# A change to a kernel

A Trainium2 kernel in raw Bass. Each change is traced through the code before it is run; then its result is given, and at the end why.

## The inputs

The reference program's inputs, by name, type and shape:

~~~text
x: float32 [32, 128, 128]
cond_256: float32 [32, 32]
L0_cond_Wq: float32 [128, 128]
L0_cond_Wk: float32 [128, 128]
L0_cond_Wv: float32 [128, 128]
L0_cond_Wo: float32 [128, 128]
L0_cond_g1w: float32 [128, 32]
L0_cond_g1b: float32 [128]
L0_cond_b1w: float32 [128, 32]
L0_cond_b1b: float32 [128]
L0_cond_g2w: float32 [128, 32]
L0_cond_g2b: float32 [128]
L0_cond_b2w: float32 [128, 32]
L0_cond_b2b: float32 [128]
L0_cond_gate_w: float32 [512, 128]
L0_cond_hid_w: float32 [512, 128]
L0_cond_out_w: float32 [128, 512]
~~~

## The kernel

This version passes the check below.

~~~python
from contextlib import ExitStack
import concourse.bass as bass
from concourse import mybir
ALU = mybir.AluOpType
ACT = mybir.ActivationFunctionType
AX = mybir.AxisListType
F32 = mybir.dt.float32
F32R = mybir.dt.float32r
BF16 = mybir.dt.bfloat16
EPS = 1e-6
def bass_cond_transformer_block(
    nc: bass.Bass,
    x: bass.AP,
    cond: bass.AP,
    mod_w: bass.AP,
    mod_b: bass.AP,
    attn_w: bass.AP,
    ffn_in_w: bass.AP,
    ffn_out_w: bass.AP,
    out: bass.AP,
):
    L, B, D = x.shape
    DT = cond.shape[0]
    H = 16
    DH = D // H
    HC = ffn_out_w.shape[1]
    NB = 4
    G = B // NB
    W = NB * L
    HALVES = 2
    HH = H // HALVES
    HQ = 4
    BEATS = 2 * NB
    BW = HALVES * HQ * L
    WIN = 2
    PB = NB // WIN
    PW = PB * L
    PIECES = WIN * HC
    VW = 32
    VROW = HH * VW + DH
    DEN = HALVES * DH
    PARTS = 3
    Q_PART = [0, 0, 0, 1, 1, 2]
    K_PART = [0, 1, 2, 0, 1, 0]
    NBUF = 3
    VBUF = 2
    PBUF = 3
    MB = NB // 2
    MROWS = H * MB
    HALF_ROWS = 64
    RAW_ROWS = 62
    SHIFT = RAW_ROWS
    STK = 16 * 2 * len(Q_PART)
    SCALE = float(DH) ** -0.5
    assert D == 128 and L == 128 and W == 512 and B % (2 * NB) == 0 and H * DH == D and HC == 4
    MEAN, INV1, SCALE1, XT1, HI1 = -30, -28, -26, -23, -15
    VALUE, KEY, QUERY = -7, -14, -13
    STACK = -12
    RAW, MAXT = -7, -3
    PV = 1
    OT, TR2, NORM, TRO, WO, X1, INV2, XT2, HI2, RESID = 2, 2, 2, 3, 3, 4, 5, 6, 7, 6
    FFN, OUT, FINAL, WSTEP = 10, 15, 17, HC + 1
    LAST = BEATS * (G - 1) + FINAL + WSTEP
    SPREAD = BEATS * G + RAW + 1 - FFN
    ctx = ExitStack()
    with ctx:
        def sb(name, shape, dt=F32):
            return ctx.enter_context(nc.sbuf_tensor(name, shape, dt))
        def bank(name, width=512):
            return ctx.enter_context(nc.psum_tensor(name, [128, width], F32))
        def sem(name):
            return ctx.enter_context(nc.semaphore(name))
        cond_s = sb("cond_s", [DT, B])
        mod_w_s = sb("mod_w_s", [DT, 4, D])
        mod_b_s = sb("mod_b_s", [D, 4])
        attn_w_s = sb("attn_w_s", [D, 4, D])
        ffn_in_s = sb("ffn_in_s", [D, 2, HC * 128])
        ffn_out_s = sb("ffn_out_s", [128, HC, D])
        qk_hi = sb("qk_hi", [D, 2, D], F32R)
        qk_lo = sb("qk_lo", [D, 2, D], F32R)
        ffn_hi = sb("ffn_hi", [D, 2, HC * 128], F32R)
        ffn_lo = sb("ffn_lo", [D, 2, HC * 128], F32R)
        mod = sb("mod", [D, 4, B])
        ident = sb("ident", [128, 128])
        mhalf = sb("mhalf", [128, NB])
        zero = sb("zero", [128, 1])
        ones = sb("ones", [H * NB, L], BF16)
        x_s = sb("x_s", [L, B * D])
        sqx = sb("sqx", [L, NB, D])
        sq1 = sb("sq1", [L, NB])
        ms1 = sb("ms1", [L, NB])
        inv1 = sb("inv1", [L, NB])
        xs1 = sb("xs1", [L, 2, NB, D])
        xn1 = sb("xn1", [D, 3, NB, L])
        xn1_hi = sb("xn1_hi", [D, W], F32R)
        xn1_lo = sb("xn1_lo", [D, W], F32R)
        qp = sb("qp", [D, 2, PARTS, W], BF16)
        kp = sb("kp", [D, 2, PARTS, W], BF16)
        q_rest = sb("q_rest", [D, W])
        k_rest = sb("k_rest", [D, W])
        qs = [sb(f"qs{u}", [128, HH, W], BF16) for u in range(NBUF)]
        ks = [sb(f"ks{u}", [128, HH, W], BF16) for u in range(NBUF)]
        va = [sb(f"va{u}", [L, NB, HALVES * VROW]) for u in range(VBUF)]
        nmax = [sb(f"nmax{u}", [L, 2 * 128]) for u in range(2)]
        shift = sb("shift", [MROWS, 2, 2, L], BF16)
        p_s = sb("p_s", [L, PBUF, BW])
        ot_s = sb("ot_s", [128, 2, 2 * L])
        rden = sb("rden", [L, H])
        o_s = sb("o_s", [L, D])
        oT_s = sb("oT_s", [D, L])
        x1 = sb("x1", [L, NB, D])
        sqx1 = sb("sqx1", [L, NB, D])
        ms2 = sb("ms2", [L, NB])
        inv2 = sb("inv2", [L, NB])
        xs2 = sb("xs2", [L, NB, D])
        xn2 = sb("xn2", [D, NB, L])
        xn2_hi = sb("xn2_hi", [D, NB, L], F32R)
        xn2_lo = sb("xn2_lo", [D, NB, L], F32R)
        th = sb("th", [128, 2, PW])
        gated = sb("gated", [128, PW])
        hT = sb("hT", [128, PIECES, PW])
        resid = sb("resid", [L, 2, NB, D])
        score = bank("score", BW)
        raw = bank("raw", BW)
        pv = bank("pv")
        tok = bank("tok")
        ffn = bank("ffn")
        proj = bank("proj")
        s_x = [sem("s_xin0"), sem("s_xin1")]
        s_xrest = sem("s_xrest")
        s_modw, s_modb, s_attnw = sem("s_modw"), sem("s_modb"), sem("s_attnw")
        s_ffnin, s_ffnout = sem("s_ffnin"), sem("s_ffnout")
        s_stack = [sem(f"s_stack{u}") for u in range(NBUF)]
        s_shiftrow = [[sem(f"s_shiftrow{u}{b}") for b in range(NB)] for u in range(NBUF)]
        s_out = sem("s_out")
        s_ident0, s_ident, s_mhalf, s_nmax0, s_ones, s_table = (sem("s_ident0"), sem("s_ident"), sem("s_mhalf"),
                                                                sem("s_nmax0"), sem("s_ones"), sem("s_table"))
        s_zero = sem("s_zero")
        s_va0 = [sem(f"s_va0{u}") for u in range(VBUF)]
        s_onerows = [sem(f"s_onerows{u}") for u in range(NBUF)]
        s_zeroq, s_zerok = [sem(f"s_zeroq{u}") for u in range(NBUF)], [sem(f"s_zerok{u}") for u in range(NBUF)]
        s_modp, s_mod, s_whi, s_wlo = sem("s_modp"), sem("s_mod"), sem("s_whi"), sem("s_wlo")
        s_sq1 = sem("s_sq1")
        s_ms1, s_inv1, s_xs1, s_xt1, s_xn1, s_hi1, s_lo1 = (sem("s_ms1"), sem("s_inv1"), sem("s_xs1"), sem("s_xt1"),
                                                            sem("s_xn1"), sem("s_hi1"), sem("s_lo1"))
        s_v, s_va = sem("s_v"), sem("s_va")
        s_q, s_qhi, s_qrest, s_qmid, s_qlo = sem("s_q"), sem("s_qhi"), sem("s_qrest"), sem("s_qmid"), sem("s_qlo")
        s_k, s_khi, s_krest, s_kmid, s_klo = sem("s_k"), sem("s_khi"), sem("s_krest"), sem("s_kmid"), sem("s_klo")
        s_raw, s_max, s_maxT, s_shi, s_slo = sem("s_raw"), sem("s_max"), sem("s_maxT"), sem("s_shi"), sem("s_slo")
        s_score, s_exp, s_pv, s_ot, s_tr2, s_rden = (sem("s_score"), sem("s_exp"), sem("s_pv"), sem("s_ot"),
                                                     sem("s_tr2"), sem("s_rden"))
        s_o, s_oTp, s_oT, s_wo, s_x1 = sem("s_o"), sem("s_oTp"), sem("s_oT"), sem("s_wo"), sem("s_x1")
        s_ms2, s_inv2, s_xs2, s_xt2, s_xn2, s_hi2, s_lo2 = (sem("s_ms2"), sem("s_inv2"), sem("s_xs2"), sem("s_xt2"),
                                                            sem("s_xn2"), sem("s_hi2"), sem("s_lo2"))
        s_up, s_tanh, s_gated, s_h, s_y, s_resid, s_fin = (sem("s_up"), sem("s_tanh"), sem("s_gated"), sem("s_h"),
                                                           sem("s_y"), sem("s_resid"), sem("s_fin"))
        def buf(g):
            return g % NBUF
        def stacked(g):
            return STK * (g // NBUF + 1)
        def shifted(g):
            return 32 * (g // NBUF + 1)
        def vbuf(g):
            return g % VBUF
        def tile_rows(e, n):
            return slice(HALF_ROWS * e, HALF_ROWS * e + n)
        def batch_cols(t):
            return slice((t // 2) * L, (t // 2) * L + L)
        def pair_cols(e, j):
            return slice((e * HQ + j) * L, (e * HQ + j + 1) * L)
        def due(T, first, n=1, every=1, since=0, floor=None):
            out = []
            for g in range(since, G):
                for i in range(n):
                    at = BEATS * g + first + every * i
                    if T == (at if floor is None else max(at, floor)):
                        out.append((g, i))
            return out
        def early(g):
            return g == 2
        def xt1_dst(g, b):
            if g < 2:
                return (score[:, 0:L], score[:, 512:512 + L], raw[:, 0:L], raw[:, 512:512 + L])[b]
            return (tok, ffn)[b % 2][:, 0:L] if early(g) else score[:, (b % 2) * 512:(b % 2) * 512 + L]
        def raw_dst(g, t):
            return score if g == 0 and t % 2 and t < BEATS - 1 else raw
        def key_dst(g):
            return pv if g == 1 else proj
        def query_dst(g):
            return (ffn, tok, proj)[min(g, 2)]
        def ffn_dst(n):
            return ffn[:] if n < SPREAD else (raw[:, 0:512], raw[:, 512:1024], ffn[:])[(n - SPREAD) % 3]
        def out_dst(g, w):
            return score[:, 0:512] if g == G - 1 and w == WIN - 1 else proj[:]
        def scores_in(T):
            return T if 0 <= T < BEATS * G else None
        def window_cols(g, w):
            return bass.ds(g * W + w * PB * D, PB * D)
        block = ctx.enter_context(nc.Block())
        @block.sync
        def _(sp):
            def stack_rows(g, dst, parts, part_of, part, ready):
                sp.wait_ge(ready, g + 1)
                for r in range(len(part_of)):
                    if part_of[r] == part:
                        sp.dma_start(dst[buf(g)][r::DH, :, :].rearrange("p h w -> p (h w)"),
                                     parts[:, g % 2, part, :]).then_inc(s_stack[buf(g)], 16)
            def shift_rows(g, half):
                for b in range(MB):
                    for i, ready in enumerate((s_shi, s_slo)):
                        sp.wait_ge(ready, 2 * g + half + 1)
                        sp.dma_start(qs[buf(g)][SHIFT + i::HALF_ROWS, :, (MB * half + b) * L:(MB * half + b + 1) * L],
                                     shift[H * b:H * (b + 1), half, i, :]).then_inc(
                                         s_shiftrow[buf(g)][MB * half + b], 16)
            def store(g, w):
                sp.wait_ge(s_fin, WIN * g + w + 1)
                sp.dma_start(out.rearrange("l b d -> l (b d)")[:, window_cols(g, w)],
                             x_s[:, window_cols(g, w)]).then_inc(s_out, 16)
            def stack(g):
                if g >= NBUF:
                    sp.wait_ge(s_score, BEATS * (g - NBUF + 1))
                else:
                    sp.wait_ge(s_zeroq[g], 1)
                    sp.wait_ge(s_zerok[g], 1)
                    sp.wait_ge(s_ones, 1)
                    for i in range(2):
                        sp.dma_start(ks[g][SHIFT + i::HALF_ROWS, :, :].rearrange("p h w -> p (h w)"),
                                     ones[:]).then_inc(s_onerows[g], 16)
                stack_rows(g, ks, kp, K_PART, 0, s_khi)
                if g == 0:
                    stack_rows(g, ks, kp, K_PART, 1, s_kmid)
                    stack_rows(g, ks, kp, K_PART, 2, s_klo)
                    stack_rows(g, qs, qp, Q_PART, 1, s_qmid)
                else:
                    stack_rows(g, qs, qp, Q_PART, 0, s_qhi)
                    stack_rows(g, ks, kp, K_PART, 1, s_kmid)
                    stack_rows(g, ks, kp, K_PART, 2, s_klo)
                    stack_rows(g, qs, qp, Q_PART, 1, s_qmid)
                stack_rows(g, qs, qp, Q_PART, 2, s_qlo)
            x_cols = x.rearrange("l b d -> l (b d)")
            sp.dma_start(x_s[:, 0:W], x_cols[:, 0:W]).then_inc(s_x[0], 16)
            sp.dma_start(mod_b_s[:], mod_b).then_inc(s_modb, 16)
            sp.dma_start(x_s[:, W:2 * W], x_cols[:, W:2 * W]).then_inc(s_x[1], 16)
            sp.dma_start(attn_w_s[:], attn_w).then_inc(s_attnw, 16)
            sp.dma_start(ffn_in_s[:], ffn_in_w).then_inc(s_ffnin, 16)
            sp.dma_start(ffn_out_s[:], ffn_out_w).then_inc(s_ffnout, 16)
            sp.dma_start(x_s[:, 2 * W:], x_cols[:, 2 * W:]).then_inc(s_xrest, 16)
            stack(0)
            stack(1)
            shift_rows(0, 0)
            for T in range(LAST + 1):
                for g, w in due(T, FINAL, WIN, WSTEP):
                    store(g, w)
                for g, half in due(T, MAXT, 2, HQ):
                    shift_rows(g, half)
                for g, _ in due(T, STACK, since=2):
                    stack(g)
            sp.wait_ge(s_out, 16 * WIN * G)
        @block.tensor
        def _(pe):
            def split_product(dst, w_hi, w_lo, v_hi, v_lo):
                pe.matmul(dst, w_hi, v_hi, start=True, stop=False)
                pe.matmul(dst, w_hi, v_lo, start=False, stop=False)
                return pe.matmul(dst, w_lo, v_hi, start=False, stop=True)
            def a_transpose(g, b, T=None):
                pe.wait_ge(s_xs1, g + 1)
                if T is not None:
                    if scores_in(T) is not None:
                        pe.wait_ge(s_exp, T + 1)
                elif g == 1:
                    pe.wait_ge(s_xn1, b + 1)
                elif early(g):
                    pe.wait_ge(s_xn1, NB * g + max(b - 1, 0))
                    pe.wait_ge(s_qrest, 2)
                pe.transpose(xt1_dst(g, b), xs1[:, g % 2, b, :], ident[:]).then_inc(s_xt1, 1)
            def a_values(g):
                pe.wait_ge(s_xn1, NB * (g + 1))
                if g == 0:
                    pe.wait_ge(s_attnw, 16)
                    pe.wait_ge(s_krest, 1)
                elif g == 1:
                    pe.wait_ge(s_va, 1)
                else:
                    pe.wait_ge(s_qrest, g + 1)
                if g >= 3:
                    pe.wait_ge(s_fin, WIN * (g - 3) + 1)
                for b in range(NB):
                    mm = pe.matmul(proj[:, b * L:(b + 1) * L], xn1[:, g % 3, b, :], attn_w_s[:, 2, :],
                                   start=True, stop=True)
                mm.then_inc(s_v, 1)
            def a_key(g):
                pe.wait_ge(s_lo1, 2 * (g + 1))
                if g == 0:
                    pe.wait_ge(s_wlo, 1)
                elif g > 1:
                    pe.wait_ge(s_va, g)
                split_product(key_dst(g)[:], qk_hi[:, 1, :], qk_lo[:, 1, :], xn1_hi[:], xn1_lo[:]).then_inc(s_k, 1)
            def a_query(g):
                if g == 1:
                    pe.wait_ge(s_mod, 4)
                elif g > 1:
                    pe.wait_ge(s_krest, g + 1)
                split_product(query_dst(g)[:], qk_hi[:, 0, :], qk_lo[:, 0, :], xn1_hi[:], xn1_lo[:]).then_inc(s_q, 1)
            def b_raw(g, t):
                if t == 0:
                    pe.wait_ge(s_stack[buf(g)], stacked(g))
                if g == 0:
                    if t == 0:
                        pe.wait_ge(s_xn1, 2 * NB)
                    if t == BEATS - 1:
                        pe.wait_ge(s_max, t)
                    elif t >= 2:
                        pe.wait_ge(s_max, t - 1)
                else:
                    pe.wait_ge(s_max, BEATS * g + t)
                for j in range(HQ):
                    for e in range(HALVES):
                        h8 = HQ * (t % 2) + j
                        mm = pe.matmul(raw_dst(g, t)[:, pair_cols(e, j)],
                                       qs[buf(g)][tile_rows(e, RAW_ROWS), h8, batch_cols(t)],
                                       ks[buf(g)][tile_rows(e, RAW_ROWS), h8, batch_cols(t)], start=True, stop=True)
                mm.then_inc(s_raw, 1)
            def b_maxT(g, half):
                pe.wait_ge(s_max, BEATS * g + HQ * (half + 1))
                if g == 0 and half == 0:
                    pe.wait_ge(s_nmax0, 2)
                    pe.wait_ge(s_krest, 2)
                pe.transpose(pv[:, 3 * L:4 * L], nmax[g % 2][:, half * 128:half * 128 + 128],
                             ident[:]).then_inc(s_maxT, 1)
            def c_score(g, t):
                if t % 2 == 0:
                    pe.wait_ge(s_shiftrow[buf(g)][t // 2], shifted(g))
                if t == 0 and g < NBUF:
                    pe.wait_ge(s_onerows[g], 32)
                if g == 0 and t == 0:
                    pe.wait_ge(s_max, BEATS - 2)
                for f, b in due(BEATS * g + t - 1, XT1, NB, 2, since=3):
                    pe.wait_ge(s_xn1, NB * f + b + 1)
                if BEATS * g + t > 0:
                    pe.wait_ge(s_exp, BEATS * g + t)
                for j in range(HQ):
                    for e in range(HALVES):
                        h8 = HQ * (t % 2) + j
                        mm = pe.matmul(score[:, pair_cols(e, j)],
                                       ks[buf(g)][tile_rows(e, HALF_ROWS), h8, batch_cols(t)],
                                       qs[buf(g)][tile_rows(e, HALF_ROWS), h8, batch_cols(t)], start=True, stop=True)
                mm.then_inc(s_score, 1)
            def c_pv(g, t, T):
                if t == 0:
                    pe.wait_ge(s_va, g + 1)
                pe.wait_ge(s_exp, BEATS * g + t + 1)
                for f, i in due(T - 1, XT2, NB, 2):
                    pe.wait_ge(s_xn2, NB * f + i + 1)
                for f, half in due(T - 1, MAXT, 2, HQ):
                    pe.wait_ge(s_slo, 2 * f + half + 1)
                for e in range(HALVES):
                    for j in range(HQ):
                        at = e * HH * VW + (HQ * (t % 2) + j) * VW
                        mm = pe.matmul(pv[VW * j:VW * j + VW, (t % 2) * L:(t % 2 + 1) * L],
                                       va[vbuf(g)][:, t // 2, at:at + VW], p_s[:, (BEATS * g + t) % PBUF, pair_cols(e, j)],
                                       start=(e == 0), stop=(e == HALVES - 1))
                mm.then_inc(s_pv, 1)
            def c_tr2(g, i):
                pe.wait_ge(s_ot, NB * g + i + 1)
                if NB * g + i > 0:
                    pe.wait_ge(s_x1, NB * g + i)
                for r in range(2):
                    mm = pe.transpose(tok[:, r * L:(r + 1) * L], ot_s[:, i % 2, r * L:(r + 1) * L], ident[:])
                mm.then_inc(s_tr2, 1)
            def c_tro(g, i):
                pe.wait_ge(s_o, NB * g + i + 1)
                pe.transpose(tok[:, 2 * L:3 * L], o_s[:], ident[:]).then_inc(s_oTp, 1)
            def c_wo(g, i):
                pe.wait_ge(s_oT, NB * g + i + 1)
                pe.matmul(tok[:, 3 * L:4 * L], oT_s[:], attn_w_s[:, 3, :], start=True, stop=True).then_inc(s_wo, 1)
            def d_xt2(g, i, T):
                pe.wait_ge(s_xs2, NB * g + i + 1)
                if g == G - 1 and i > 0:
                    pe.wait_ge(s_xn2, NB * g + i)
                for f, n in due(T, OT, NB, 2):
                    pe.wait_ge(s_ot, NB * f + n + 1)
                pe.transpose(pv[:, 2 * L:3 * L], xs2[:, i, :], ident[:]).then_inc(s_xt2, 1)
            def d_gate_up(g, p):
                w, ch = divmod(p, HC)
                if g == 0 and p == 0:
                    pe.wait_ge(s_wlo, 2)
                if ch == 0:
                    pe.wait_ge(s_lo2, NB * g + PB * (w + 1))
                n = PIECES * g + p
                if 0 < n < SPREAD:
                    pe.wait_ge(s_h, n)
                elif SPREAD <= n < SPREAD + 2:
                    pe.wait_ge(s_max, BEATS * G)
                elif n >= SPREAD + 2:
                    pe.wait_ge(s_h, n - 2)
                cs = slice(ch * 128, ch * 128 + 128)
                hi, lo = (x[:, PB * w:PB * (w + 1), :].rearrange("d b l -> d (b l)") for x in (xn2_hi, xn2_lo))
                split_product(ffn_dst(n)[:, 0:PW], ffn_hi[:, 0, cs], ffn_lo[:, 0, cs], hi, lo)
                split_product(ffn_dst(n)[:, PW:2 * PW], ffn_hi[:, 1, cs], ffn_lo[:, 1, cs], hi, lo).then_inc(s_up, 1)
            def d_out(g, w, half):
                if g == 0 and w == 0 and half == 0:
                    pe.wait_ge(s_ffnout, 16)
                if half == 0:
                    pe.wait_ge(s_qrest, min(g + 4 + w, G))
                    pe.wait_ge(s_va, min(g + 3 + w, G))
                    if g == G - 1 and w == WIN - 1:
                        pe.wait_ge(s_exp, BEATS * G)
                    elif g + w > 0:
                        pe.wait_ge(s_fin, WIN * g + w)
                pe.wait_ge(s_h, PIECES * g + HC * w + 2 * half + 2)
                for ch in (2 * half, 2 * half + 1):
                    for b in range(PB):
                        mm = pe.matmul(out_dst(g, w)[:, b * D:(b + 1) * D], hT[:, HC * w + ch, b * L:(b + 1) * L],
                                       ffn_out_s[:, ch, :], start=(ch == 0 and b == 0), stop=(ch == HC - 1),
                                       skip_group_check=True)
                mm.then_inc(s_y, 1)
            def unread_products(n):
                for _ in range(n):
                    pe.matmul(proj[:, 0:2 * D], qk_hi[:, 1, :], qk_hi[:].rearrange("d n e -> d (n e)"), start=True, stop=True)
            pe.wait_ge(s_modw, 32)
            for i in range(4):
                mm = pe.matmul(tok[:, i * B:(i + 1) * B], mod_w_s[:, i, :], cond_s[:], start=True, stop=True)
            mm.then_inc(s_modp, 1)
            pe.wait_ge(s_mod, 4)
            pe.wait_ge(s_ident, 1)
            for b in range(NB):
                a_transpose(0, b)
            a_key(0)
            a_query(0)
            for b in range(NB):
                a_transpose(1, b)
            pe.wait_ge(s_krest, 1)
            unread_products(24)
            a_key(1)
            a_query(1)
            b_raw(0, 0)
            b_raw(0, 1)
            unread_products(4)
            b_raw(0, 2)
            unread_products(4)
            b_raw(0, 3)
            unread_products(4)
            b_raw(0, 4)
            b_maxT(0, 0)
            b_raw(0, 5)
            a_transpose(2, 0)
            a_transpose(2, 1)
            a_values(0)
            a_transpose(2, 2)
            b_raw(0, 6)
            a_transpose(2, 3)
            for T in range(LAST + 1):
                for g, t in due(T, 0, BEATS):
                    c_score(g, t)
                for g, t in due(T, RAW, BEATS):
                    b_raw(g, t)
                for g, t in due(T, PV, BEATS):
                    c_pv(g, t, T)
                for g, i in due(T, TRO, NB, 2):
                    c_tro(g, i)
                for g, p in due(T, FFN, PIECES):
                    d_gate_up(g, p)
                for g, half in due(T, MAXT, 2, HQ):
                    b_maxT(g, half)
                for g, b in due(T, XT1, NB, 2, since=3):
                    a_transpose(g, b, T)
                for w in range(WIN):
                    for g, half in due(T, OUT + WSTEP * w, 2):
                        d_out(g, w, half)
                for g, i in due(T, WO, NB, 2):
                    c_wo(g, i)
                for g, i in due(T, XT2, NB, 2):
                    d_xt2(g, i, T)
                for g, i in due(T, TR2, NB, 2):
                    c_tr2(g, i)
                for g, _ in due(T, VALUE, since=1):
                    a_values(g)
                for g, _ in due(T, KEY, since=2):
                    a_key(g)
                for g, _ in due(T, QUERY, since=2):
                    a_query(g)
        @block.scalar
        def _(act):
            def a_mean(g):
                act.wait_ge(s_xrest, 16)
                act.wait_ge(s_inv1, g)
                for b in range(NB):
                    act.activation(sqx[:, b, :], x_s[:, bass.ds(g * W + b * D, D)], ACT.Square, scale=float(D) ** -0.5,
                                   accum_out=sq1[:, b:b + 1]).then_inc(s_sq1, 1)
            def a_norm(g, b):
                act.wait_ge(s_xt1, NB * g + b + 1)
                if b == 0 and g >= 3:
                    act.wait_ge(s_v, g - 2)
                    act.wait_ge(s_lo1, 2 * (g - 2))
                act.activation(xn1[:, g % 3, b, :], xt1_dst(g, b), ACT.Identity,
                               scale=mod[:, 0, bass.ds(g * NB + b, 1)],
                               bias=mod[:, 1, bass.ds(g * NB + b, 1)]).then_inc(s_xn1, 1)
            def a_values(g):
                act.wait_ge(s_v, g + 1)
                if g < VBUF:
                    act.wait_ge(s_va0[g], 3)
                else:
                    act.wait_ge(s_pv, BEATS * (g - VBUF + 1))
                heads = va[vbuf(g)][:].rearrange("l b (e q) -> l (b e) q", e=HALVES)[:, :, 0:HH * VW]
                act.activation(heads.rearrange("l n (h v) -> l n h v", v=VW)[:, :, :, 0:DH],
                               proj[:].rearrange("l (n h d) -> l n h d", h=HH, d=DH), ACT.Copy).then_inc(s_va, 1)
            def a_high(g, ready, src, dst, done):
                act.wait_ge(ready, g + 1)
                if g > 1:
                    act.wait_ge(s_stack[buf(g - 2)], stacked(g - 2))
                act.activation(dst[:, g % 2, 0, :], src[:], ACT.Copy).then_inc(done, 1)
            def a_middle(g, ready, rest, dst, done):
                act.wait_ge(ready, g + 1)
                act.activation(dst[:, g % 2, 1, :], rest[:], ACT.Copy).then_inc(done, 1)
            def c_exp(g, t):
                n = BEATS * g + t
                act.wait_ge(s_score, n + 1)
                if n >= PBUF:
                    act.wait_ge(s_pv, n - PBUF + 1)
                act.activation(p_s[:, n % PBUF, :], score[:], ACT.Exp, scale=SCALE).then_inc(s_exp, 1)
            def c_ot(g, i):
                act.wait_ge(s_pv, BEATS * g + 2 * i + 2)
                if NB * g + i >= 2:
                    act.wait_ge(s_tr2, NB * g + i - 1)
                act.activation(ot_s[:, i % 2, :], pv[:, 0:2 * L], ACT.Copy).then_inc(s_ot, 1)
            def c_oT(g, i):
                act.wait_ge(s_oTp, NB * g + i + 1)
                if NB * g + i > 0:
                    act.wait_ge(s_wo, NB * g + i)
                act.activation(oT_s[:], tok[:, 2 * L:3 * L], ACT.Copy).then_inc(s_oT, 1)
            def d_norm(g, i):
                act.wait_ge(s_xt2, NB * g + i + 1)
                if g > 0:
                    act.wait_ge(s_lo2, NB * (g - 1) + i + 1)
                act.activation(xn2[:, i, :], pv[:, 2 * L:3 * L], ACT.Identity,
                               scale=mod[:, 2, bass.ds(g * NB + i, 1)],
                               bias=mod[:, 3, bass.ds(g * NB + i, 1)]).then_inc(s_xn2, 1)
            def d_tanh(g, p):
                n = PIECES * g + p
                if n == 0:
                    act.wait_ge(s_table, 1)
                act.wait_ge(s_up, n + 1)
                if n >= 2:
                    act.wait_ge(s_gated, n - 1)
                act.activation(th[:, p % 2, :], ffn_dst(n)[:, 0:PW], ACT.Tanh, scale=0.5).then_inc(s_tanh, 1)
            def zero_fill(dst, done):
                act.activation(dst, zero[:].to_broadcast([128, dst.shape[1]]), ACT.Copy).then_inc(done, 1)
            def stack_high_queries():
                act.wait_ge(s_qhi, 1)
                act.wait_ge(s_zeroq[0], 1)
                for r in range(len(Q_PART)):
                    if Q_PART[r] == 0:
                        act.dma_start(qs[0][r::DH, :, :].rearrange("p h w -> p (h w)"),
                                      qp[:, 0, 0, :]).then_inc(s_stack[0], 16)
            act.dma_start(mod_w_s[:], mod_w).then_inc(s_modw, 16)
            act.dma_start(cond_s[:], cond).then_inc(s_modw, 16)
            act.wait_ge(s_mhalf, 1)
            act.activation(th[:, 0, 0:NB], mhalf[:], ACT.Exp).then_inc(s_table, 1)
            act.wait_ge(s_zero, 1)
            zero_fill(qs[1][:].rearrange("d h w -> d (h w)").bitcast(F32), s_zeroq[1])
            act.wait_ge(s_modp, 1)
            act.wait_ge(s_modb, 16)
            for i in range(4):
                act.activation(mod[:, i, :], tok[:, i * B:(i + 1) * B], ACT.Identity,
                               bias=mod_b_s[:, i:i + 1]).then_inc(s_mod, 1)
            act.wait_ge(s_mod, 4)
            for b in range(NB):
                a_norm(0, b)
            a_high(0, s_k, key_dst(0), kp, s_khi)
            a_middle(0, s_krest, k_rest, kp, s_kmid)
            a_high(0, s_q, query_dst(0), qp, s_qhi)
            a_norm(1, 0)
            a_norm(1, 1)
            a_middle(0, s_qrest, q_rest, qp, s_qmid)
            stack_high_queries()
            a_norm(1, 2)
            a_norm(1, 3)
            a_high(1, s_k, key_dst(1), kp, s_khi)
            a_high(1, s_q, query_dst(1), qp, s_qhi)
            a_middle(1, s_krest, k_rest, kp, s_kmid)
            a_middle(1, s_qrest, q_rest, qp, s_qmid)
            a_mean(2)
            a_mean(3)
            zero_fill(va[1][:].rearrange("l b v -> l (b v)"), s_va0[1])
            a_norm(2, 0)
            a_norm(2, 1)
            a_values(0)
            a_norm(2, 2)
            a_norm(2, 3)
            for T in range(LAST + 1):
                for g, _ in due(T, KEY + 1, since=2):
                    a_high(g, s_k, key_dst(g), kp, s_khi)
                for g, _ in due(T, QUERY + 1, since=2):
                    a_high(g, s_q, query_dst(g), qp, s_qhi)
                for g, t in due(T, 0, BEATS):
                    c_exp(g, t)
                for g, i in due(T, OT, NB, 2):
                    c_ot(g, i)
                for g, _ in due(T, KEY + 1, since=2):
                    a_middle(g, s_krest, k_rest, kp, s_kmid)
                for g, i in due(T, TRO, NB, 2):
                    c_oT(g, i)
                for g, p in due(T, FFN, PIECES):
                    d_tanh(g, p)
                for g, _ in due(T, MEAN, since=4):
                    a_mean(g)
                for g, i in due(T, XT2, NB, 2):
                    d_norm(g, i)
                for g, b in due(T, XT1, NB, 2, since=3):
                    a_norm(g, b)
                for g, _ in due(T, QUERY + 1, since=2):
                    a_middle(g, s_qrest, q_rest, qp, s_qmid)
                for g, _ in due(T, VALUE, since=1):
                    a_values(g)
        @block.vector
        def _(dve):
            def a_mean(g):
                dve.wait_ge(s_x[g], 16)
                dve.wait_ge(s_inv1, g)
                for b in range(NB):
                    xb = x_s[:, bass.ds(g * W + b * D, D)]
                    dve.scalar_tensor_tensor(out=sqx[:, b, :], in0=xb, scalar=1.0 / D, in1=xb,
                                             op0=ALU.mult, op1=ALU.mult, accum_out=sq1[:, b:b + 1]).then_inc(s_sq1, 1)
            def a_hi(g, n):
                dve.wait_ge(s_xn1, NB * g + 2 * n + 2)
                if n == 0 and g > 0:
                    dve.wait_ge(s_q, g)
                    dve.wait_ge(s_lo1, 2 * g)
                dve.tensor_copy(xn1_hi[:, 2 * n * L:2 * (n + 1) * L],
                                xn1[:, g % 3, 2 * n:2 * n + 2, :].rearrange("d b l -> d (b l)")).then_inc(s_hi1, 1)
            def a_rest(g, src, parts, rest, high, lowest, done):
                dve.wait_ge(high, g + 1)
                if g > 0:
                    dve.wait_ge(lowest, g)
                dve.tensor_tensor(rest[:], src[:], parts[:, g % 2, 0, :], ALU.subtract).then_inc(done, 1)
            def lowest_first(rest, parts, mid, done):
                dve.wait_ge(mid, 1)
                dve.tensor_tensor(parts[:, 0, 2, :], rest[:], parts[:, 0, 1, :], ALU.subtract).then_inc(done, 1)
            def scale_first(g):
                dve.wait_ge(s_inv1, g + 1)
                dve.tensor_tensor(xs1[:, g], x_s[:, g * W:(g + 1) * W].rearrange("l (b d) -> l b d", b=NB),
                                  inv1[:].unsqueeze(2).to_broadcast([L, NB, D]), ALU.mult).then_inc(s_xs1, 1)
            def lo_first(n):
                dve.wait_ge(s_hi1, n + 1)
                at = slice(2 * n * L, 2 * (n + 1) * L)
                dve.tensor_tensor(xn1_lo[:, at], xn1[:, 0, 2 * n:2 * n + 2, :].rearrange("d b l -> d (b l)"),
                                  xn1_hi[:, at].bitcast(F32), ALU.subtract).then_inc(s_lo1, 1)
            def b_max(g, t):
                dve.wait_ge(s_raw, BEATS * g + t + 1)
                if t == 0:
                    if g == 0:
                        dve.wait_ge(s_nmax0, 2)
                    if g >= 2:
                        dve.wait_ge(s_maxT, 2 * (g - 1))
                at = 128 * (t // HQ) + H * (t // 2 % MB)
                heads = nmax[g % 2][:, at:at + H].rearrange("l (e q j) -> l e q j", e=HALVES, q=2)
                dve.tensor_reduce(heads[:, :, t % 2, :],
                                  raw_dst(g, t)[:].rearrange("l (e j m) -> l e j m", e=HALVES, j=HQ),
                                  AX.X, ALU.max, negate=True).then_inc(s_max, 1)
            def b_shift(g, half):
                dve.wait_ge(s_maxT, 2 * g + half + 1)
                if g > 0:
                    for b in range(MB):
                        dve.wait_ge(s_shiftrow[buf(g - 1)][MB * half + b], shifted(g - 1))
                dve.tensor_copy(shift[:, half, 0, :], pv[0:MROWS, 3 * L:4 * L]).then_inc(s_shi, 1)
                dve.wait_ge(s_shi, 2 * g + half + 1)
                dve.tensor_tensor(shift[:, half, 1, :], pv[0:MROWS, 3 * L:4 * L], shift[:, half, 0, :],
                                  ALU.subtract).then_inc(s_slo, 1)
            def c_norm(g, i):
                n = NB * g + i
                dve.wait_ge(s_tr2, n + 1)
                heads = tok[:, 0:2 * L].rearrange("l (q v) -> l q v", v=VW)
                dve.reciprocal(rden[:].rearrange("l (q e) -> l q e", e=HALVES),
                               heads[:, :, DEN:DEN + HALVES]).then_inc(s_rden, 1)
                dve.wait_ge(s_rden, n + 1)
                if n > 0:
                    dve.wait_ge(s_oTp, n)
                dve.tensor_tensor(o_s[:].rearrange("l (q e d) -> l q e d", e=HALVES, d=DH),
                                  heads[:, :, 0:DEN].rearrange("l q (e d) -> l q e d", e=HALVES),
                                  rden[:].rearrange("l (q e) -> l q e", e=HALVES).unsqueeze(3).to_broadcast(
                                      [L, H // HALVES, HALVES, DH]), ALU.mult).then_inc(s_o, 1)
            def c_x1(g, i):
                n = NB * g + i
                dve.wait_ge(s_wo, n + 1)
                if g > 0:
                    dve.wait_ge(s_xs2, n - NB + 1)
                    if i == 0:
                        dve.wait_ge(s_resid, WIN * g)
                dve.tensor_tensor(x1[:, i, :], tok[:, 3 * L:4 * L], x_s[:, bass.ds(g * W + i * D, D)],
                                  ALU.add).then_inc(s_x1, 1)
                dve.wait_ge(s_x1, n + 1)
                dve.tensor_tensor_reduce(sqx1[:, i, :], x1[:, i, :], x1[:, i, :], 1.0 / D, EPS, ALU.mult, ALU.add,
                                         ms2[:, i:i + 1]).then_inc(s_ms2, 1)
            def d_hi(g, i):
                dve.wait_ge(s_xn2, NB * g + i + 1)
                if g > 0:
                    dve.wait_ge(s_up, PIECES * (g - 1) + HC * (i // PB + 1))
                    dve.wait_ge(s_lo2, NB * (g - 1) + i + 1)
                dve.tensor_copy(xn2_hi[:, i, :], xn2[:, i, :]).then_inc(s_hi2, 1)
            def d_hidden(g, p):
                n = PIECES * g + p
                w, ch = divmod(p, HC)
                dve.wait_ge(s_tanh, n + 1)
                if n > 0:
                    dve.wait_ge(s_h, n)
                dve.scalar_tensor_tensor(out=gated[:], in0=th[:, p % 2, :], scalar=1.0, in1=ffn_dst(n)[:, 0:PW],
                                         op0=ALU.add, op1=ALU.mult).then_inc(s_gated, 1)
                dve.wait_ge(s_gated, n + 1)
                if g > 0:
                    dve.wait_ge(s_y, 2 * WIN * (g - 1) + 2 * w + ch // 2 + 1)
                dve.scalar_tensor_tensor(out=hT[:, p, :], in0=gated[:], scalar=0.5, in1=ffn_dst(n)[:, PW:2 * PW],
                                         op0=ALU.mult, op1=ALU.mult).then_inc(s_h, 1)
            def d_final(g, w):
                dve.wait_ge(s_y, 2 * WIN * g + 2 * w + 2)
                dve.wait_ge(s_resid, WIN * g + w + 1)
                dve.tensor_tensor(x_s[:, window_cols(g, w)], out_dst(g, w)[:, 0:PB * D],
                                  resid[:, g % 2, PB * w:PB * (w + 1), :].rearrange("l b d -> l (b d)"),
                                  ALU.add).then_inc(s_fin, 1)
            def zero_queries(u):
                dve.memset(qs[u][:].bitcast(F32), 0.0).then_inc(s_zeroq[u], 1)
            def zero_values(u):
                dve.memset(va[u][:], 0.0).then_inc(s_va0[u], 1)
            dve.memset(ones[:], 1.0).then_inc(s_ones, 1)
            zero_queries(0)
            a_mean(0)
            scale_first(0)
            a_mean(1)
            dve.wait_ge(s_attnw, 16)
            dve.tensor_copy(qk_hi[:], attn_w_s[:, 0:2, :]).then_inc(s_whi, 1)
            for n in range(2):
                a_hi(0, n)
                lo_first(n)
            scale_first(1)
            a_rest(0, key_dst(0), kp, k_rest, s_khi, s_klo, s_krest)
            a_rest(0, query_dst(0), qp, q_rest, s_qhi, s_qlo, s_qrest)
            a_hi(1, 0)
            lowest_first(q_rest, qp, s_qmid, s_qlo)
            a_hi(1, 1)
            zero_values(0)
            a_rest(1, key_dst(1), kp, k_rest, s_khi, s_klo, s_krest)
            a_rest(1, query_dst(1), qp, q_rest, s_qhi, s_qlo, s_qrest)
            for t in range(HQ):
                b_max(0, t)
            b_shift(0, 0)
            for t in range(HQ, BEATS - 1):
                b_max(0, t)
            for T in range(LAST + 1):
                for g, w in due(T, FINAL, WIN, WSTEP):
                    d_final(g, w)
                for g, i in due(T, X1, NB, 2):
                    c_x1(g, i)
                for g, i in due(T, HI2, NB, 2):
                    d_hi(g, i)
                for g, _ in due(T, QUERY + 1, since=2):
                    a_rest(g, query_dst(g), qp, q_rest, s_qhi, s_qlo, s_qrest)
                for g, _ in due(T, KEY + 1, since=2):
                    a_rest(g, key_dst(g), kp, k_rest, s_khi, s_klo, s_krest)
                for g, t in due(T, RAW, BEATS):
                    b_max(g, t)
                for g, half in due(T, MAXT, 2, HQ):
                    b_shift(g, half)
                if T == HQ:
                    dve.wait_ge(s_ffnin, 16)
                    dve.tensor_copy(ffn_hi[:], ffn_in_s[:]).then_inc(s_whi, 1)
                for g, p in due(T, FFN, PIECES):
                    d_hidden(g, p)
                for g, i in due(T, NORM, NB, 2):
                    c_norm(g, i)
                for g, _ in due(T, HI1, since=2):
                    a_hi(g, 0)
                    a_hi(g, 1)
        @block.gpsimd
        def _(pool):
            def a_inv(g):
                pool.wait_ge(s_sq1, NB * (g + 1))
                pool.tensor_scalar(ms1[:], sq1[:], EPS, None, ALU.add).then_inc(s_ms1, 1)
                pool.wait_ge(s_ms1, g + 1)
                if g > 0:
                    pool.wait_ge(s_xs1, g)
                pool.tensor_tensor(inv1[:], ms1[:], mhalf[:], ALU.pow).then_inc(s_inv1, 1)
            def a_scale(g):
                pool.wait_ge(s_inv1, g + 1)
                if g > 1:
                    pool.wait_ge(s_xt1, NB * (g - 1))
                pool.tensor_tensor(xs1[:, g % 2], x_s[:, bass.ds(g * W, W)].rearrange("l (b d) -> l b d", b=NB),
                                   inv1[:].unsqueeze(2).to_broadcast([L, NB, D]), ALU.mult).then_inc(s_xs1, 1)
            def a_lo(g, n):
                pool.wait_ge(s_hi1, 2 * g + n + 1)
                if n == 0 and g > 0:
                    pool.wait_ge(s_q, g)
                at = slice(2 * n * L, 2 * (n + 1) * L)
                pool.tensor_tensor(xn1_lo[:, at], xn1[:, g % 3, 2 * n:2 * n + 2, :].rearrange("d b l -> d (b l)"),
                                   xn1_hi[:, at].bitcast(F32), ALU.subtract).then_inc(s_lo1, 1)
            def a_lowest(g, rest, parts, mid, done):
                pool.wait_ge(mid, g + 1)
                if g > 1:
                    pool.wait_ge(s_stack[buf(g - 2)], stacked(g - 2))
                pool.tensor_tensor(parts[:, g % 2, 2, :], rest[:], parts[:, g % 2, 1, :],
                                   ALU.subtract).then_inc(done, 1)
            def d_inv(g, i):
                n = NB * g + i
                pool.wait_ge(s_ms2, n + 1)
                if n > 0:
                    pool.wait_ge(s_xs2, n)
                pool.tensor_tensor(inv2[:, i:i + 1], ms2[:, i:i + 1], mhalf[:, 0:1], ALU.pow).then_inc(s_inv2, 1)
            def d_scale(g, i):
                pool.wait_ge(s_inv2, NB * g + i + 1)
                if g > 0:
                    pool.wait_ge(s_xt2, NB * (g - 1) + i + 1)
                pool.tensor_tensor(xs2[:, i, :], x1[:, i, :], inv2[:, i:i + 1].to_broadcast([L, D]),
                                   ALU.mult).then_inc(s_xs2, 1)
            def d_lo(g, i):
                pool.wait_ge(s_hi2, NB * g + i + 1)
                if g > 0:
                    pool.wait_ge(s_up, PIECES * (g - 1) + HC * (i // PB + 1))
                pool.tensor_tensor(xn2_lo[:, i, :], xn2[:, i, :], xn2_hi[:, i, :].bitcast(F32),
                                   ALU.subtract).then_inc(s_lo2, 1)
            def d_resid(g, w):
                pool.wait_ge(s_x1, NB * g + PB * (w + 1))
                if g > 1:
                    pool.wait_ge(s_fin, WIN * (g - 2) + w + 1)
                pool.tensor_tensor(resid[:, g % 2, PB * w:PB * (w + 1), :], x1[:, PB * w:PB * (w + 1), :],
                                   x_s[:, window_cols(g, w)].rearrange("l (b d) -> l b d", b=PB),
                                   ALU.add).then_inc(s_resid, 1)
            def zero_keys(u):
                pool.memset(ks[u][:].bitcast(F32), 0.0).then_inc(s_zerok[u], 1)
            def zero_queries(u):
                pool.memset(qs[u][:].bitcast(F32), 0.0).then_inc(s_zeroq[u], 1)
            def surround_values(u):
                pool.wait_ge(s_va0[u], 1)
                for e in range(HALVES):
                    heads = va[u][:, :, e * HH * VW:(e + 1) * HH * VW].rearrange("l b (h v) -> l b h v", v=VW)
                    pool.memset(heads[:, :, :, DEN + e:DEN + e + 1], 1.0).then_inc(s_va0[u], 1)
            pool.memset(mhalf[:], -0.5).then_inc(s_mhalf, 1)
            pool.memset(ident[:], 0.0).then_inc(s_ident0, 1)
            pool.memset(nmax[0][:], 0.0).then_inc(s_nmax0, 1)
            pool.memset(nmax[1][:], 0.0).then_inc(s_nmax0, 1)
            pool.memset(zero[:], 0.0).then_inc(s_zero, 1)
            pool.wait_ge(s_ident0, 1)
            pool.affine_select(out=ident[:], in_=ident[:], compare_op=ALU.not_equal, fill=1.0, base=0,
                               pattern=[[-1, 128]], channel_multiplier=1).then_inc(s_ident, 1)
            zero_keys(0)
            zero_keys(1)
            pool.wait_ge(s_mhalf, 1)
            a_inv(0)
            a_inv(1)
            pool.wait_ge(s_whi, 1)
            pool.tensor_tensor(qk_lo[:], attn_w_s[:, 0:2, :], qk_hi[:].bitcast(F32), ALU.subtract).then_inc(s_wlo, 1)
            a_lowest(0, k_rest, kp, s_kmid, s_klo)
            a_lo(1, 0)
            a_lo(1, 1)
            a_lowest(1, k_rest, kp, s_kmid, s_klo)
            a_lowest(1, q_rest, qp, s_qmid, s_qlo)
            surround_values(0)
            a_inv(2)
            a_scale(2)
            a_inv(3)
            a_scale(3)
            zero_queries(2)
            zero_keys(2)
            surround_values(1)
            for T in range(LAST + 1):
                for g, i in due(T, INV2, NB, 2):
                    d_inv(g, i)
                    d_scale(g, i)
                for g, i in due(T, HI2, NB, 2):
                    d_lo(g, i)
                for g, w in due(T, RESID, WIN, HC):
                    d_resid(g, w)
                for g, _ in due(T, KEY + 1, since=2):
                    a_lowest(g, k_rest, kp, s_kmid, s_klo)
                for g, _ in due(T, QUERY + 1, since=2):
                    a_lowest(g, q_rest, qp, s_qmid, s_qlo)
                for g, _ in due(T, HI1, since=2):
                    a_lo(g, 0)
                    a_lo(g, 1)
                if T == HQ + 1:
                    pool.wait_ge(s_whi, 2)
                    pool.tensor_tensor(ffn_lo[:], ffn_in_s[:], ffn_hi[:].bitcast(F32), ALU.subtract).then_inc(s_wlo, 1)
                for g, _ in due(T, INV1, since=4):
                    a_inv(g)
                for g, _ in due(T, SCALE1, since=4):
                    a_scale(g)
def kernel(x, cond_256, L0_cond_Wq, L0_cond_Wk, L0_cond_Wv, L0_cond_Wo, L0_cond_g1w, L0_cond_g1b, L0_cond_b1w,
           L0_cond_b1b, L0_cond_g2w, L0_cond_g2b, L0_cond_b2w, L0_cond_b2b, L0_cond_gate_w, L0_cond_hid_w,
           L0_cond_out_w):
    import numpy as np
    import concourse.bacc as bacc
    from concourse.bass_utils import run_bass_kernel_spmd
    heads, dim = 16, 128
    x, cond = np.asarray(x), np.asarray(cond_256)
    wq, wk, wv, wo = (np.asarray(w) for w in (L0_cond_Wq, L0_cond_Wk, L0_cond_Wv, L0_cond_Wo))
    def half_dim_head(w):
        return w.reshape(2, heads // 2, dim // heads, dim).transpose(0, 2, 1, 3).reshape(dim, dim)
    def pair_rows(w):
        return w.reshape(2, 2, heads // 4, dim // heads, dim).transpose(1, 2, 0, 3, 4).reshape(dim, dim)
    hid = np.asarray(L0_cond_gate_w).shape[0]
    arrays = {
        "x": x.transpose(1, 0, 2),
        "cond": cond.T,
        "mod_w": np.stack([np.asarray(w).T for w in (L0_cond_g1w, L0_cond_b1w, L0_cond_g2w, L0_cond_b2w)], axis=1),
        "mod_b": np.stack([np.asarray(b) for b in (L0_cond_g1b, L0_cond_b1b, L0_cond_g2b, L0_cond_b2b)], axis=1),
        "attn_w": np.stack([half_dim_head(wq).T, half_dim_head(wk).T, wv.T, pair_rows(wo.T)], axis=1),
        "ffn_in_w": np.stack([np.asarray(L0_cond_gate_w).T, np.asarray(L0_cond_hid_w).T], axis=1),
        "ffn_out_w": np.asarray(L0_cond_out_w).T.reshape(hid // 128, 128, dim).transpose(1, 0, 2),
    }
    arrays = {f"in_{n}": np.ascontiguousarray(a) for n, a in arrays.items()}
    nc = bacc.Bacc("TRN2", target_bir_lowering=False, num_devices=1)
    aps = [nc.dram_tensor(n, a.shape, mybir.dt.from_np(a.dtype), kind="ExternalInput").ap() for n, a in arrays.items()]
    batch, length, _ = x.shape
    out = nc.dram_tensor("out_y", (length, batch, dim), F32, kind="ExternalOutput").ap()
    bass_cond_transformer_block(nc, *aps, out)
    r = run_bass_kernel_spmd(nc, [arrays], core_ids=[0])
    return np.ascontiguousarray(r.results[0]["out_y"].transpose(1, 0, 2))
~~~

## The check

Each version is built for the chip and then run in the instruction-level simulator with its race detector on. The run must end, and the outputs must be finite and agree with the reference within bounds. A version can fail by a data race, a semaphore race, a deadlock, NaN or inf, wrong values, a read of memory that it has not written, or a refusal by the build. The simulator fills memory that was never written with NaN and refuses most reads of bytes that still belong to an earlier tile.

## Change 1, to the kernel above

~~~diff
--- before.py
+++ after.py
@@ -57,9 +57,9 @@
     VALUE, KEY, QUERY = -7, -14, -13
     STACK = -12
     RAW, MAXT = -7, -3
-    PV = 1
+    PV = 2
     OT, TR2, NORM, TRO, WO, X1, INV2, XT2, HI2, RESID = 2, 2, 2, 3, 3, 4, 5, 6, 7, 6
-    FFN, OUT, FINAL, WSTEP = 10, 15, 17, HC + 1
+    FFN, OUT, FINAL, WSTEP = 10, 15, 16, HC + 2
     LAST = BEATS * (G - 1) + FINAL + WSTEP
     SPREAD = BEATS * G + RAW + 1 - FFN
     ctx = ExitStack()
@@ -349,7 +349,7 @@
                 if t == 0:
                     pe.wait_ge(s_va, g + 1)
                 pe.wait_ge(s_exp, BEATS * g + t + 1)
-                for f, i in due(T - 1, XT2, NB, 2):
+                for f, i in due(T - 2, XT2, NB, 2):
                     pe.wait_ge(s_xn2, NB * f + i + 1)
                 for f, half in due(T - 1, MAXT, 2, HQ):
                     pe.wait_ge(s_slo, 2 * f + half + 1)
@@ -454,8 +454,9 @@
                     c_score(g, t)
                 for g, t in due(T, RAW, BEATS):
                     b_raw(g, t)
-                for g, t in due(T, PV, BEATS):
-                    c_pv(g, t, T)
+                for g, i in due(T, PV, NB, 2):
+                    c_pv(g, 2 * i, T)
+                    c_pv(g, 2 * i + 1, T)
                 for g, i in due(T, TRO, NB, 2):
                     c_tro(g, i)
                 for g, p in due(T, FFN, PIECES):
@@ -465,8 +466,9 @@
                 for g, b in due(T, XT1, NB, 2, since=3):
                     a_transpose(g, b, T)
                 for w in range(WIN):
-                    for g, half in due(T, OUT + WSTEP * w, 2):
-                        d_out(g, w, half)
+                    for g, _ in due(T, OUT + WSTEP * w):
+                        d_out(g, w, 0)
+                        d_out(g, w, 1)
                 for g, i in due(T, WO, NB, 2):
                     c_wo(g, i)
                 for g, i in due(T, XT2, NB, 2):
~~~

### Trace

1. Hunks in diff order.
- `PV = 1` becomes `PV = 2`. This touches the tick of `c_pv`, the `pv` bank, `p_s` and `s_pv`.
- `FINAL` goes 17 to 16 and `WSTEP` 5 to 6. This touches `d_out`, `d_final`, `store`, `LAST`, and through them `proj`, `s_y`, `s_fin` and `x_s`.
- The `s_xn2` wait in `c_pv` goes from `due(T - 1, XT2, NB, 2)` to `due(T - 2, ...)`.
- The PE loop issues `c_pv` for steps 2i and 2i+1 together, at T = 8g+2+2i.
- The PE loop issues both halves of `d_out` together, at T = 8g+15 and 8g+21.

2. New `c_pv` ticks. Formerly step t ran at 8g+1+t. Now (0,0) and (0,1) run at T=2, (0,2) and (0,3) at T=4, (0,6) and (0,7) at T=8. Odd steps keep their tick and even steps move one tick later. Odd ticks now contain no `c_pv` at all.

3. Can `p_s` with three slots deadlock? `c_exp` n waits for `s_pv` of n-2, so for product n-3. For n=3, product 0 runs at T=2. For n=4, product 1 also runs at T=2. For n=9, product 6 runs at T=8. At T the pair needs `s_exp` of T, which is exponential T-1, and that one needs product T-4 or older. `c_ot` at T=8g+2+2i waits for `s_pv` of 8g+2i+2, supplied on the same PE tick. No cycle exists, and slot n%3 is released by exactly product n-3.

4. Can the new pair overwrite columns that `c_ot` still reads? `c_tr2(g, i)` at the same even tick executes `pe.wait_ge(s_ot, NB * g + i + 1)`. The next pair is two ticks later in the PE queue, so that wait closes it. Inside the pair, step 2i writes columns 0:L and step 2i+1 writes L:2L. Each quadrant's group runs start then stop before the second step clears its bits, and clearing bits leaves data in place.

5. Values buffer: `a_values(g)` on ACT waits for `s_pv` of `BEATS * (g - VBUF + 1)`, the last product of g-2. That product still runs at 8g-8, while `a_values` is at 8g-7. Closed.

6. `d_out` and `d_final`. For g=0, w=0: T=15 needs `s_h` of 2 and then 4, and piece 3 is at T=13. For w=1: T=21 needs 8, and piece 7 is at T=17. The w=1 wait for `s_qrest` of 5 concerns `a_query(4)` at T=19, with its subtraction at T=20. The `s_va` wait of 4 concerns `a_values(3)` at T=17. `d_final` follows at T=16 and T=22.

7. Reuse of `proj`: `a_key(4)` at T=18 waits for `s_va` of 4. `a_values(3)` itself waited for `s_fin` of 1, given at T=16. `a_values(4)` at T=25 waits for `s_fin` of 3, from T=24. `d_out(1,0)` at T=23 waits for `s_fin` of 2, given at T=22. All are earlier in their queues, so no hang arises.

8. Reuse of `hT`: `d_hidden(1,4)` at T=22 waits for `s_y` of 3, now given at T=21. Closed. `LAST` offsets are 16+6=22 and formerly 17+5=22. The last group's w=1 at offset 21, its `d_final` and its `store` at 22 all lie inside the loop.

9. Now the `pv` bank against other engines. PE writes it in `c_pv`, `d_xt2` (columns 2L:3L) and `b_maxT` (columns 3L:4L). ACT reads it in `c_ot` and `d_norm`, DVE in `b_shift`. All are full-height or share quadrants, in one 2 KiB bank. The Trainium skill's PSUM page says that two engines in one bank and quadrant at once collide even at disjoint columns, and that guarding must be by bank.

10. `c_pv` against `d_norm`: XT2 ticks are even, so the even-tick pair finds them with T-2. The transpose at T=6 is covered by the pair at T=8. The pair at T also guards `d_xt2` at T against the previous `d_norm`, for as long as pairs run. At the tail, `if g == G - 1 and i > 0` covers it.

11. `c_pv` and `d_xt2` against `b_shift`: `b_maxT` is at odd ticks, 8g-3 and 8g+1. The pair on the following even tick finds it with `due(T - 1, MAXT, 2, HQ)` and waits for `s_slo`. Closed.

12. `b_maxT` against `d_norm`: which line orders them? Formerly, at odd T, `c_pv` waited for `s_xn2` of the transpose at T-1 and stood before `b_maxT` in that tick. That wait has left the odd ticks. Take T=8 and 9. At T=8, PE issues `d_xt2(0,1)`, and ACT's `d_norm(0,1)` reads `pv[:, 2L:3L]`, giving `s_xn2` its second count. At T=9, PE issues `b_maxT(1,1)` into `pv[:, 3L:4L]`.

13. Waits on PE between those two, tested for an indirect order:
- `c_tr2(0,3)`: `s_ot` of 4 and `s_x1` of 3. `c_ot(0,3)` stands before `d_norm(0,1)` in ACT's tick 8.
- `c_score(1,1)`: `s_exp` of 9, an exponential also ahead of that `d_norm`.
- `b_raw(2,0)`, where G allows: `s_stack[2]` and `s_max` of 16.
- `c_tro(0,3)`: `s_o` of 4, from DVE `c_norm` at T=8.
- `b_maxT(1,1)`: `s_max` of 16, from `b_max(1,7)` at T=8.
- FFN starts at T=10, so no gate product intervenes.

DVE first demands `s_xn2` of 2 in `d_hi(0,1)` at T=9, after every DVE count above. `d_hi(0,0)` at T=7 demands only 1. None of these waits implies that `d_norm(0,1)` has finished.

14. Does the later pattern repair it? At T=13, `b_maxT(2,0)` follows `d_xt2(0,3)` of T=12. `d_gate_up` there waits for `s_h` of T=12, whose tanh precedes `d_norm` on ACT. `s_lo2` is waited for only when `ch == 0`, on even ticks. The gap recurs.

15. The gap is usually hidden in time: `c_tro(0,3)` needs transposes, a reciprocal and a multiply after `d_xt2(0,1)`, while `d_norm` is one short activation. Overlap is therefore unlikely in a timed run, but the two accesses remain unordered.

16. Weighing: slots, deadlock, `proj`, `hT` and the tail all close. The one fault is the lost order between ACT's read in `d_norm(0,1)` and PE's write in `b_maxT(1,1)`, in one `pv` bank. The guard was moved with even ticks in view, while `b_maxT` on odd ticks depended on it. A data race by bank is the forecast. A pass remains possible if the detector needs actual overlap or shared columns.

Verdict before the run: it fails with a data race (chance of passing: 27 in 100).

### Result

The version failed with a data race.

~~~text
PsumBankConflict: PSUM bank conflict (core 0): PE WRITE(pv) and the earlier Activation READ(pv) both use PSUM bank 4, partitions 0-31, and nothing orders them: the earlier instruction is Activation instruction #72 and engine PE is only synchronized with Activation instructions through #71.
Prior Instruction I-3740 : ACT Activation wait:S[s_xt2]>=2 out=[dt.float32@xn2_set+128:[[512, 128], [1, 128]]] in=[dt.float32@pv_set+256:[[512, 128], [1, 128]], dt.float32@mod_set+97:[[128, 128], [1, 1]], dt.float32@mod_set+65:[[128, 128], [1, 1]], 0] func=ActivationFunctionType.Identity  update:S[s_xn2]++1
Current Instruction I-891 :  PE Matmult wait:S[s_max]>=16 out=[dt.float32@pv_set+384:[[512, 128], [1, 128]]] in=[dt.float32@ident_set:[[128, 128], [1, 128]], dt.float32@nmax1_set+128:[[256, 128], [1, 128]]] start_tensor_calc=True stop_tensor_calc=True is_transpose=True tile_size=(128, 128) tile_position=(0, 0)  update:S[s_maxT]++1
~~~

## Trying a fix

Step 12 found it: Activation instruction #72 is `d_norm(0, 1)`, reading `pv` from column 256 after `s_xt2` reaches 2. PE's I-891 is `b_maxT(1, 1)`, writing `pv` from column 384 after `s_max` reaches 16. PE is synchronized only through #71.

~~~diff
--- before.py
+++ after.py
@@ -463,4 +463,6 @@
                     d_gate_up(g, p)
                 for g, half in due(T, MAXT, 2, HQ):
+                    for f, i in due(T - 1, XT2, NB, 2):
+                        pe.wait_ge(s_xn2, NB * f + i + 1)
                     b_maxT(g, half)
                 for g, b in due(T, XT1, NB, 2, since=3):
~~~

At T=9 the new wait asks for `s_xn2` of 2, at T=13 for 4, and likewise in later groups, so `d_norm` ends before `b_maxT` writes. The transpose it needs is already issued on the preceding even tick, and ACT needs no later PE work to reach `d_norm`, so no deadlock is expected. The remaining risk is a second fault in the regrouped products or the moved `d_out` and `d_final`; their traced waits close. Chance of passing: 90 in 100.

The patched version passed the check.

The run confirms that the wait on `s_xn2` removes the conflict in `pv`; the patched version was not run on a chip. The patch cures the fault, because `s_xn2` is incremented by the read itself. It gives up the freedom of `b_maxT`, and of the PE instructions queued behind it, to issue before the preceding `d_norm` ends, and keeps every line of the change. The regrouped `c_pv`, the regrouped `d_out` and the moved `d_final` were tested only together.

## Why change 1 failed

The rule comes from the message and the Trainium skill's PSUM page: accesses by two engines must be ordered per bank and quadrant, not per column. By that page a real overlap raises an error and returns wrong data to the reader. Whether the two overlap in time on a chip was not tested.

Before the change, `c_pv` on the odd ticks carried the wait on `s_xn2` and stood ahead of `b_maxT` in the PE queue.

The trace in hindsight. Steps 12 and 13 decided it: they named the exact pair and showed that no other PE wait covers it. Step 9's list of the accesses to `pv` is incomplete: `key_dst(1)` is `pv` too, so `a_key(1)` writes it and `a_high(1)` and `a_rest(1)` read it before the loop, in code that the change leaves alone. Step 14's recurrence at T=13 holds: `d_gate_up(0,3)` waits for `s_h` of 3, whose `d_tanh` stands ahead of `d_norm(0,3)` on ACT. The same two added lines cover it.

Step 15's "Overlap is therefore unlikely in a timed run" rests on a guess about durations, not run. The result settles step 16's doubt: the checker objects to unordered accesses at disjoint columns. The trace named no second fault, and the patched version keeps the change's other edits and passes, so the closings in steps 3 to 8 agree with that run.

To carry over. When a wait-carrying instruction is moved to other ticks, list every later instruction on that queue that relied on its waits, and check each PSUM access against other engines by bank and quadrant, even at different columns.
